# Operand split from fp32r rounding, reordered projection and bias accumulation, and a rebalanced pipeline schedule

A Trainium2 kernel in raw Bass, reviewed for correctness before it was run.

## The reference

~~~python
import numpy as np
import jax
import jax.numpy as jnp
def _softmax(x, axis=-1):
    return jax.nn.softmax(x, axis=axis)
def _gelu(x):
    return jax.nn.gelu(x, approximate=True)
def _silu(x):
    return jax.nn.silu(x)
def _sigmoid(x):
    return jax.nn.sigmoid(x)
def _layernorm(x, axis=-1, eps=1e-05):
    m = jnp.mean(x, axis=axis, keepdims=True)
    v = jnp.var(x, axis=axis, keepdims=True)
    return (x - m) / jnp.sqrt(v + eps)
def _scatter_add(tgt, idx, src, axis=0):
    return tgt.at[idx].add(src)
def _segment_sum(src, seg, n):
    return jax.ops.segment_sum(src, seg, n)
kernel_name = 'mk_adj_resnorm_d1_adj_r2_f619af'
def setup_inputs(seed: int=0):
    np.random.seed(seed)
    _w = jnp.asarray
    def _rec_inputs():
        import jax
        import jax.numpy as jnp
        _gk = jax.random.key(seed)
        x = -0.0002928 + 1 * jax.random.normal(jax.random.fold_in(_gk, 1), (8, 1024, 128), jnp.float32)
        _w = (1.0 + jnp.arange(1024, dtype=jnp.float32)) ** (-0.5)
        _w = _w / _w.mean()
        _pij = jnp.clip(0.015625 * _w[:, None] * _w[None, :], 0.0, 1.0)
        _a = jax.random.uniform(jax.random.fold_in(_gk, 2), (8, 1024, 1024)) < _pij
        adj = _a.astype(jnp.int32)
        return (x, adj)
    x, adj = _rec_inputs()
    def _L0_gnn_setup():
        import jax, jax.numpy as jnp
        import numpy as np
        B, N, D_IN, D_OUT, R = (8, 1024, 128, 128, 4)
        key = jax.random.key(seed)
        k1, k2, k3, k4 = jax.random.split(key, 4)
        x = jax.random.normal(k1, (B, N, D_IN), dtype=jnp.float32)
        adj = jnp.zeros((1,), dtype=jnp.float32)
        relation = jax.random.randint(k2, (B, N, N), 0, R + 1, dtype=jnp.int32)
        weight = jax.random.normal(k3, (R, D_IN, D_OUT), dtype=jnp.float32) * 0.05
        bias = jax.random.normal(k4, (D_OUT,), dtype=jnp.float32) * 0.05
        return {'x': x, 'adj': adj, 'relation': relation, 'weight': weight, 'bias': bias}
    _L0_gnn_all = _L0_gnn_setup()
    _L0_gnn_in = {k: v for k, v in _L0_gnn_all.items() if k in ('adj', 'weight', 'bias')}
    del _L0_gnn_all
    return {'x': x, 'adj': adj, 'L0_gnn_adj': _L0_gnn_in['adj'], 'L0_gnn_weight': _L0_gnn_in['weight'], 'L0_gnn_bias': _L0_gnn_in['bias']}
def reference(x, adj, L0_gnn_adj, L0_gnn_weight, L0_gnn_bias):
    import jax
    import jax.numpy as jnp
    def _L0_gnn_ref(x, adj, relation, weight, bias):
        import jax, jax.numpy as jnp
        import numpy as np
        B, N, D_IN, D_OUT, R = (8, 1024, 128, 128, 4)
        rel_ids = jnp.arange(1, weight.shape[0] + 1, dtype=relation.dtype)
        masks = (relation[None] == rel_ids[:, None, None, None]).astype(x.dtype)
        h = jnp.einsum('rbnm,bmd->rbnd', masks, x)
        y = jnp.einsum('rbnd,rdo->bno', h, weight)
        return y + bias
    x = _layernorm(x + _L0_gnn_ref(x, L0_gnn_adj, adj, L0_gnn_weight, L0_gnn_bias), axis=-1)
    return x
_drawn_inputs = setup_inputs
def setup_inputs(seed=0):
    import zlib
    import numpy as np
    out = dict(_drawn_inputs(seed))
    spreads = {}
    factors = {}
    for name, (base, spread) in spreads.items():
        noise = np.random.default_rng([zlib.crc32(name.encode()), seed]).standard_normal(out[name].shape)
        drawn = base * np.exp(spread * noise) if base else spread * noise
        out[name] = jnp.asarray(drawn.astype(out[name].dtype))
    for name, factor in factors.items():
        out[name] = (out[name] * factor).astype(out[name].dtype)
    return out
~~~

## The kernel before

This version passed the check below.

~~~python
import concourse.bass as bass
from concourse import mybir
from contextlib import ExitStack
WORD = 4
CH = 4
SET = 60.0
CAP = 2.0
FULL = 2048.5
TOP_BITS = 0xFFFFF000
def relational_layer(nc, x, adj, weight, bias, out):
    fp32, fp32r, bf16 = mybir.dt.float32, mybir.dt.float32r, mybir.dt.bfloat16
    code = mybir.dt.float8e5
    i32, u32, u8 = mybir.dt.int32, mybir.dt.uint32, mybir.dt.uint8
    ALU, ACT, AX = mybir.AluOpType, mybir.ActivationFunctionType, mybir.AxisListType
    B, N, D = x.shape
    R = weight.shape[0]
    P = 128
    TILES = N // P
    J = N // (WORD * P)
    O = TILES // CH
    OP = O * P
    HT = 2 * O
    UNITS = CH * B
    HALVES = 2 * B
    NADJ = 8
    NX = 4
    NMASK = 4
    NMT = 4
    NTOTAL = 3
    NBANK = 3
    NTP = 3
    NY = 2
    BANK = 512
    EPS = 1e-5
    LAST = B - 1
    PARTS = (0, 32, 64)
    x_p = x.rearrange("b (p t) d -> b p (t d)", p=P)
    out_p = out.rearrange("b (p t) d -> b p (t d)", p=P)
    adj_p = adj.rearrange("b (p c o) m -> b c p (o m)", p=P, c=CH)
    ctx = ExitStack()
    with ctx:
        def sb(name, shape, dt):
            return ctx.enter_context(nc.sbuf_tensor(name, shape, dt))
        def pb(name, shape, dt):
            return ctx.enter_context(nc.psum_tensor(name, shape, dt))
        def sem(name):
            return ctx.enter_context(nc.semaphore(name))
        adj_sb = sb("adj_sb", [P, NADJ, O * N], i32)
        mask = sb("mask", [P, NMASK, O * N], u8)
        maskT = sb("maskT", [P, NMT, J, WORD, OP], fp32r)
        counts = sb("counts", [P, UNITS], fp32)
        x_sb = sb("x_sb", [P, NX, TILES, D], fp32)
        x_top = sb("x_top", [P, TILES, D], u32)
        x_hi = sb("x_hi", [P, 2, TILES, D], fp32r)
        x_lo = sb("x_lo", [P, 2, TILES, D], fp32r)
        h_sb = sb("h_sb", [P, 2, HT, P], fp32)
        w_sb = sb("w_sb", [P, R, D], fp32)
        bias_rows = sb("bias_rows", [P, D], fp32)
        bias_rest = sb("bias_rest", [P, D], fp32)
        bias_fine = sb("bias_fine", [P, D], fp32)
        bias_parts = sb("bias_parts", [P, HT, D], bf16)
        spread = sb("spread", [P, P], bf16)
        identity = sb("identity", [P, P], fp32)
        ones = sb("ones", [P, P], fp32)
        power = sb("power", [P, TILES], fp32)
        total = sb("total", [P, NTOTAL, TILES, D], fp32)
        stats = sb("stats", [P, 2, TILES, 6], fp32)
        mean_var = sb("mean_var", [P, 2, TILES, 2], fp32)
        var_eps = sb("var_eps", [P, 2, TILES], fp32)
        minus_mean = sb("minus_mean", [P, 2, TILES], fp32)
        scale = sb("scale", [P, 2, TILES], fp32)
        shift = sb("shift", [P, 2, TILES], fp32)
        out_sb = sb("out_sb", [P, B, TILES, D], fp32)
        above = sb("above", [P, 2], fp32)
        warm = sb("warm", [P, BANK], bf16)
        scratch = sb("scratch", [P, R * CH + 2], fp32)
        act_scratch = sb("act_scratch", [P, R * CH + 1], fp32)
        flag = sb("flag", [1, 1], i32)
        h_all = adj_sb[:, CH:CH + 2].rearrange("d n w -> d (n w)").bitcast(fp32).rearrange(
            "d (r t p) -> d r t p", r=R, t=TILES)
        h_ps = pb("h_ps", [P, NBANK, BANK], fp32)
        y_ps = pb("y_ps", [P, NY, HT, D], fp32)
        tp_ps = pb("tp_ps", [P, NTP, BANK], fp32)
        weights_loaded = sem("weights_loaded")
        bias_cleared = sem("bias_cleared")
        bias_loaded = sem("bias_loaded")
        bias_split = sem("bias_split")
        const_set = sem("const_set")
        warm_set = sem("warm_set")
        scratch_set = sem("scratch_set")
        x_loaded = [sem(f"x_loaded{s}") for s in range(NX)]
        adj_loaded = [sem(f"adj_loaded{s}") for s in range(NADJ)]
        masked = sem("masked")
        turned = sem("turned")
        expanded = sem("expanded")
        topped = sem("topped")
        hi_made = sem("hi_made")
        lo_made = sem("lo_made")
        multiplied = sem("multiplied")
        h_copied = sem("h_copied")
        projected = sem("projected")
        added = sem("added")
        measured = sem("measured")
        aggregated = sem("aggregated")
        var_ready = sem("var_ready")
        negated = sem("negated")
        scaled = sem("scaled")
        shifted = sem("shifted")
        normed = sem("normed")
        act_normed = sem("act_normed")
        stored = sem("stored")
        flag_step = sem("flag_step")
        flag_counted = sem("flag_counted")
        flag_ready = sem("flag_ready")
        g_loaded = sem("g_loaded")
        g_topped = sem("g_topped")
        g_split = sem("g_split")
        g_masked = sem("g_masked")
        g_turned = sem("g_turned")
        g_expanded = sem("g_expanded")
        g_multiplied = sem("g_multiplied")
        g_h_copied = sem("g_h_copied")
        g_projected = sem("g_projected")
        g_added = sem("g_added")
        g_measured = sem("g_measured")
        g_aggregated = sem("g_aggregated")
        g_var_ready = sem("g_var_ready")
        g_scaled = sem("g_scaled")
        g_normed = sem("g_normed")
        g_stored = sem("g_stored")
        ALL = slice(0, TILES)
        HALF = [slice(0, HT), slice(HT, TILES)]
        QUARTER = [slice(c * O, (c + 1) * O) for c in range(CH)]
        def flat(tiles):
            return tiles.rearrange("p t d -> p (t d)")
        def upper(values):
            return values.bitcast(bf16).rearrange("p (d two) -> p two d", two=2)[:, 1, :]
        def load_adj(eng, b, ch, slot, done):
            eng.dma_start(adj_sb[:, slot], adj_p[b, ch]).then_inc(done, 16)
        def load_x(eng, b, slot, done):
            eng.dma_start(flat(x_sb[:, slot]), x_p[b]).then_inc(done, 16)
        def store(eng, b, place, tiles, done):
            eng.dma_start(out_p[b][:, tiles.start * D:tiles.stop * D], flat(out_sb[:, place, tiles])).then_inc(done, 16)
        def take_top(x_slot, done):
            nc.vector.tensor_scalar(flat(x_top[:, :]), flat(x_sb[:, x_slot]).bitcast(u32), TOP_BITS, None,
                                    ALU.bitwise_and).then_inc(done, 1)
        def take_lo(eng, x_slot, slot, done):
            eng.tensor_tensor(flat(x_lo[:, slot]), flat(x_sb[:, x_slot]), flat(x_top[:, :]).bitcast(fp32),
                              ALU.subtract).then_inc(done, 1)
        def turn_words(of, bank, done):
            words = of.bitcast(fp32).rearrange("p (o k j) -> p o j k", o=O, j=J)
            for j in range(J):
                for o in range(O):
                    place = (j * O + o) * P
                    last = nc.tensor.transpose(tp_ps[:, bank, place:place + P], words[:, o, j], identity[:, :])
            last.then_inc(done, 1)
        def turned_codes(bank):
            return tp_ps[:, bank].bitcast(code).rearrange("k (j q e) -> k j e q", j=J, e=WORD)
        def part_products(part, slot, places, bank, first, last_part):
            n = (places.stop - places.start) * OP
            for t in range(TILES):
                last = nc.tensor.matmul(h_ps[:, bank, 0:n], (x_hi, x_lo)[part][:, slot, t, :],
                                        maskT[:, places, t // WORD, t % WORD, :],
                                        start=(first and t == 0), stop=(last_part and t == TILES - 1))
            return last
        def spread_bias(y, tiles):
            n = tiles.stop - tiles.start
            nc.tensor.matmul(y[:, 0:n, :], spread[:, :], bias_parts[:, 0:n, :], start=True, stop=False)
        def project(h_of, y, relations, tiles, done, by):
            for n, s in enumerate(range(tiles.start, tiles.stop)):
                for r in range(relations):
                    last = nc.tensor.matmul(y[:, n, :], h_of(r)[:, s], w_sb[:, r, :], start=False,
                                            stop=(r == relations - 1 and s == tiles.stop - 1))
            last.then_inc(done, by)
        def measure_rows(slot, place, tiles, done, by):
            for s in range(tiles.start, tiles.stop):
                last = nc.vector.bn_stats(stats[:, slot, s, :], total[:, place, s, :])
            last.then_inc(done, by)
        def aggregate_rows(slot, tiles, done, by):
            for s in range(tiles.start, tiles.stop):
                last = nc.vector.bn_aggr(mean_var[:, slot, s, :], stats[:, slot, s, :])
            last.then_inc(done, by)
        def lift_variance(slot, tiles, done, by):
            nc.vector.tensor_scalar(var_eps[:, slot, tiles], mean_var[:, slot, tiles, 1], EPS, None, ALU.add).then_inc(done, by)
        def row_scales(slot, tiles, done, by):
            nc.gpsimd.tensor_tensor(scale[:, slot, tiles], var_eps[:, slot, tiles], power[:, tiles], ALU.pow).then_inc(done, by)
        def normalize(b, slot, place, tiles, done, by):
            for s in tiles:
                last = nc.vector.tensor_scalar(out_sb[:, b, s, :], total[:, place, s, :], mean_var[:, slot, s, 0:1],
                                               scale[:, slot, s:s + 1], ALU.subtract, ALU.mult)
            last.then_inc(done, by)
        block = ctx.enter_context(nc.Block())
        @block.sync
        def _(sp):
            def load_unit(u):
                if u >= NADJ:
                    sp.wait_ge(masked, u - NADJ + 1)
                load_adj(sp, u // CH, u % CH, u % NADJ, adj_loaded[u % NADJ])
            def load_batch(b):
                if b >= NX:
                    sp.wait_ge(added, CH * (b - NX + 1))
                load_x(sp, b, b % NX, x_loaded[b % NX])
            load_unit(0)
            load_batch(0)
            for u in range(1, UNITS):
                load_unit(u)
                if u % CH == (2 if u >= CH else 3) and u // CH + 1 < B:
                    load_batch(u // CH + 1)
            for b in range(LAST):
                sp.wait_ge(normed, CH * (b + 1))
                sp.wait_ge(act_normed, CH * (b + 1))
                store(sp, b, b, ALL, stored)
            sp.wait_ge(normed, CH * LAST + 2)
            sp.wait_ge(act_normed, CH * LAST + 2)
            store(sp, LAST, LAST, HALF[0], stored)
            for c in range(2):
                sp.wait_ge(normed, CH * LAST + 3 + c)
                sp.wait_ge(act_normed, CH * LAST + 3)
                store(sp, LAST, LAST, QUARTER[2 + c], stored)
            sp.wait_ge(flag_ready, 1)
            again = sp.value_load(flag[0:1, 0:1], min_val=0, max_val=P)
            sp.wait_ge(stored, 16 * (LAST + 3))
            with sp.If(again > 0):
                sp.dma_start(w_sb[:, 1:R, :], weight[1:R].rearrange("r d o -> d r o")).then_inc(weights_loaded, 16)
                sp.sem_inc(g_stored, 16)
                with sp.Fori(0, B) as b:
                    sp.wait_ge(g_stored, 16 * (b + 1))
                    load_x(sp, b, 0, g_loaded)
                    for ch in range(CH):
                        load_adj(sp, b, ch, ch, g_loaded)
                    sp.wait_ge(g_normed, b + 1)
                    store(sp, b, 0, ALL, g_stored)
                sp.wait_ge(g_stored, 16 * (B + 1))
            sp.end_ifs()
        @block.gpsimd
        def _(pool):
            nc.gpsimd.memset(warm[:, :], 0.0).then_inc(warm_set, 1)
            nc.gpsimd.memset(bias_rows[:, :], 0.0).then_inc(bias_cleared, 1)
            nc.gpsimd.memset(ones[:, :], 1.0).then_inc(const_set, 1)
            pool.wait_ge(const_set, 1)
            nc.gpsimd.affine_select(identity[:, :], ones[:, :], [[-1, P]], ALU.is_equal, 0.0, base=0,
                                    channel_multiplier=1).then_inc(const_set, 1)
            nc.gpsimd.memset(power[:, :], -0.5).then_inc(const_set, 1)
            nc.gpsimd.memset(spread[:, :], 1.0).then_inc(const_set, 1)
            nc.gpsimd.memset(bias_parts[:, :, :], 0.0).then_inc(bias_split, 1)
            def split_bias():
                pool.wait_ge(bias_loaded, 16 * len(PARTS))
                nc.gpsimd.tensor_tensor(bias_rest[:, :], bias_rows[:, :], upper(bias_rows[:, :]),
                                        ALU.subtract).then_inc(bias_split, 1)
                pool.wait_ge(bias_split, 2)
                nc.gpsimd.tensor_tensor(bias_fine[:, :], bias_rest[:, :], upper(bias_rest[:, :]),
                                        ALU.subtract).then_inc(bias_split, 1)
            def hi(b):
                pool.wait_ge(topped, b + 1)
                if b >= 2:
                    pool.wait_ge(multiplied, CH * (b - 1))
                nc.gpsimd.tensor_copy(flat(x_hi[:, b % 2]), flat(x_top[:, :]).bitcast(fp32)).then_inc(hi_made, 1)
            def lo(b):
                take_lo(nc.gpsimd, b % NX, b % 2, lo_made)
            def scales(b, tiles, count, by):
                pool.wait_ge(var_ready, count)
                if b >= 2:
                    pool.wait_ge(normed, CH * (b - 1))
                    pool.wait_ge(act_normed, CH * (b - 1))
                nc.gpsimd.tensor_scalar(minus_mean[:, b % 2, tiles], mean_var[:, b % 2, tiles, 0], -1.0, 0.0,
                                        ALU.mult, ALU.add).then_inc(negated, by)
                row_scales(b % 2, tiles, scaled, by)
                pool.wait_ge(scaled, count)
                pool.wait_ge(negated, count)
                nc.gpsimd.tensor_tensor(shift[:, b % 2, tiles], minus_mean[:, b % 2, tiles], scale[:, b % 2, tiles],
                                        ALU.mult).then_inc(shifted, by)
            def scales_half(hf):
                scales(hf // 2, HALF[hf % 2], 2 * (hf + 1), 2)
            split_bias()
            hi(0)
            lo(0)
            for b in range(B):
                if b + 1 < B:
                    hi(b + 1)
                if b >= 1:
                    scales_half(2 * b - 1)
                if b + 1 < B:
                    lo(b + 1)
                scales_half(2 * b)
            scales(LAST, QUARTER[2], 2 * (HALVES - 1) + 1, 1)
            pool.wait_ge(var_ready, 2 * HALVES)
            row_scales(LAST % 2, QUARTER[3], scaled, 1)
            pool.wait_ge(flag_ready, 1)
            again = pool.value_load(flag[0:1, 0:1], min_val=0, max_val=P)
            with pool.If(again > 0):
                with pool.Fori(0, B) as b:
                    pool.wait_ge(g_topped, b + 1)
                    take_lo(nc.gpsimd, 0, 0, g_split)
                    nc.gpsimd.tensor_copy(flat(x_hi[:, 0]), flat(x_top[:, :]).bitcast(fp32)).then_inc(g_split, 1)
                    pool.wait_ge(g_var_ready, b + 1)
                    row_scales(0, ALL, g_scaled, 1)
            pool.end_ifs()
        @block.scalar
        def _(act):
            def expand(u):
                act.wait_ge(turned, u + 1)
                if u >= NMT:
                    act.wait_ge(multiplied, u - NMT + 1)
                nc.scalar.activation(maskT[:, u % NMT], turned_codes(u % NTP), ACT.Copy,
                                     accum_out=counts[:, u:u + 1]).then_inc(expanded, 1)
            def copy_half(hf):
                act.wait_ge(multiplied, 2 * (hf + 1))
                if hf >= 2:
                    act.wait_ge(projected, 2 * (hf - 1))
                nc.scalar.activation(h_sb[:, hf % 2].rearrange("d t p -> d (t p)"), h_ps[:, hf % NBANK],
                                     ACT.Copy).then_inc(h_copied, 2)
            def copy_quarter(hf, c):
                act.wait_ge(multiplied, 2 * hf + c + 1)
                if hf >= 2:
                    act.wait_ge(projected, 2 * (hf - 1))
                nc.scalar.activation(h_sb[:, hf % 2, QUARTER[c]].rearrange("d t p -> d (t p)"),
                                     h_ps[:, (hf + c) % NBANK, 0:OP], ACT.Copy).then_inc(h_copied, 1)
            def finish(b, tiles, count, by):
                act.wait_ge(shifted, count)
                for s in tiles:
                    last = nc.scalar.activation(out_sb[:, b, s, :], total[:, b % NTOTAL, s, :], ACT.Identity,
                                                bias=shift[:, b % 2, s:s + 1], scale=scale[:, b % 2, s:s + 1])
                last.then_inc(act_normed, by)
            def finish_half(hf):
                finish(hf // 2, range(HT * (hf % 2) + 1, HT * (hf % 2) + HT, O), 2 * (hf + 1), 2)
            act.wait_ge(bias_cleared, 1)
            for q in PARTS:
                act.dma_start(bias_rows[q:q + 1, :], bias.unsqueeze(0)).then_inc(bias_loaded, 16)
            act.dma_start(w_sb[:, 0, :], weight[0]).then_inc(weights_loaded, 16)
            expand(0)
            expand(1)
            copy_quarter(0, 0)
            expand(2)
            copy_quarter(0, 1)
            expand(3)
            for hf in range(1, HALVES - 1):
                if hf >= 2:
                    copy_half(hf - 1)
                expand(2 * hf + 2)
                expand(2 * hf + 3)
                if hf >= 3:
                    finish_half(hf - 3)
            copy_half(HALVES - 2)
            finish_half(HALVES - 4)
            copy_quarter(HALVES - 1, 0)
            finish_half(HALVES - 3)
            copy_quarter(HALVES - 1, 1)
            finish_half(HALVES - 2)
            finish(LAST, (HT + 1,), 2 * (HALVES - 1) + 1, 1)
            act.wait_ge(scratch_set, 1)
            act.wait_ge(flag_ready, 1)
            again = act.value_load(flag[0:1, 0:1], min_val=0, max_val=P)
            with act.If(again > 0):
                with act.Fori(0, B) as b:
                    for r in range(R):
                        for half in range(2):
                            for ch in (2 * half, 2 * half + 1):
                                k = CH * R * b + CH * r + ch
                                act.wait_ge(g_turned, k + 1)
                                if r > 0:
                                    act.wait_ge(g_multiplied, 2 * R * b + 2 * r + half - 1)
                                nc.scalar.copy(act_scratch[:, CH * r + ch + 1:CH * r + ch + 2], act_scratch[:, 0:1])
                                nc.scalar.activation(maskT[:, ch], turned_codes(ch % NTP), ACT.Copy).then_inc(g_expanded, 1)
                            act.wait_ge(g_multiplied, 2 * R * b + 2 * r + half + 1)
                            nc.scalar.copy(h_all[:, r, HALF[half]].rearrange("d t p -> d (t p)"),
                                           h_ps[:, half]).then_inc(g_h_copied, 1)
            act.end_ifs()
        @block.vector
        def _(dve):
            nc.vector.memset(act_scratch[:, :], 0.0).then_inc(scratch_set, 1)
            def convert(u):
                dve.wait_ge(adj_loaded[u % NADJ], 16 * (u // NADJ + 1))
                if u >= NMASK:
                    dve.wait_ge(turned, u - NMASK + 1)
                nc.vector.tensor_scalar(mask[:, u % NMASK], adj_sb[:, u % NADJ].bitcast(u32), CAP, SET,
                                        ALU.min, ALU.mult).then_inc(masked, 1)
            def top(b):
                dve.wait_ge(x_loaded[b % NX], 16 * (b // NX + 1))
                if b >= 1:
                    dve.wait_ge(hi_made, b)
                    dve.wait_ge(lo_made, b)
                take_top(b % NX, topped)
            def add(b, y, tiles, count, by):
                dve.wait_ge(projected, count)
                if b >= NTOTAL:
                    dve.wait_ge(act_normed, CH * (b - NTOTAL + 1))
                nc.vector.tensor_tensor(total[:, b % NTOTAL, tiles], y, x_sb[:, b % NX, tiles], ALU.add).then_inc(added, by)
            def measure(b, tiles, count, by):
                dve.wait_ge(added, count)
                measure_rows(b % 2, b % NTOTAL, tiles, measured, by)
            def variances(b, tiles, count, by):
                dve.wait_ge(measured, count)
                aggregate_rows(b % 2, tiles, aggregated, by)
                dve.wait_ge(aggregated, count)
                lift_variance(b % 2, tiles, var_ready, by)
            def finish(b, tiles, count, by):
                dve.wait_ge(scaled, count)
                normalize(b, b % 2, b % NTOTAL, tiles, normed, by)
            def add_half(hf):
                add(hf // 2, y_ps[:, hf % NY], HALF[hf % 2], 2 * (hf + 1), 2)
            def measure_half(hf):
                if hf >= 4:
                    dve.wait_ge(shifted, 2 * (hf - 3))
                measure(hf // 2, HALF[hf % 2], 2 * (hf + 1), 2)
                variances(hf // 2, HALF[hf % 2], 2 * (hf + 1), 2)
            def finish_half(hf):
                finish(hf // 2, range(HT * (hf % 2), HT * (hf % 2) + HT, O), 2 * (hf + 1), 2)
            def add_quarter(c):
                add(LAST, y_ps[:, (1 + c) % NY, 0:O], QUARTER[2 + c], 2 * (HALVES - 1) + c + 1, 1)
            def measure_quarter(c):
                count = 2 * (HALVES - 1) + c + 1
                measure(LAST, QUARTER[2 + c], count, 1)
                variances(LAST, QUARTER[2 + c], count, 1)
            def finish_quarter(c, tiles):
                finish(LAST, tiles, 2 * (HALVES - 1) + c + 1, 1)
            def find_others():
                dve.wait_ge(expanded, UNITS)
                nc.vector.reduce_max(above[:, 0:1], counts[:, :], AX.X).then_inc(flag_step, 1)
                dve.wait_ge(flag_step, 1)
                nc.vector.tensor_scalar(above[:, 1:2], above[:, 0:1], FULL, None, ALU.is_gt).then_inc(flag_step, 1)
            def place_bias():
                dve.wait_ge(bias_split, 3)
                for q, part in zip(PARTS, (bias_rows, bias_rest, bias_fine)):
                    last = nc.vector.tensor_copy(bias_parts[q:q + 1], upper(part[q:q + 1, :]).unsqueeze(1).to_broadcast(
                        [1, HT, D]))
                last.then_inc(bias_split, 1)
            convert(0)
            top(0)
            place_bias()
            for u in (1, 2, 3):
                convert(u)
            top(1)
            convert(4)
            convert(5)
            for hf in range(1, HALVES - 1):
                for u in (2 * hf + 4, 2 * hf + 5):
                    if u < UNITS:
                        convert(u)
                if hf % 2 == 0 and hf // 2 + 1 < B:
                    top(hf // 2 + 1)
                add_half(hf - 1)
                measure_half(hf - 1)
                if hf >= 2:
                    finish_half(hf - 2)
            find_others()
            add_half(HALVES - 2)
            measure_half(HALVES - 2)
            finish_half(HALVES - 3)
            dve.wait_ge(flag_counted, 1)
            nc.vector.tensor_copy(flag[:, :], tp_ps[0:1, 0, 0:1]).then_inc(flag_ready, 1)
            add_quarter(0)
            measure_quarter(0)
            finish_half(HALVES - 2)
            add_quarter(1)
            measure_quarter(1)
            finish_quarter(0, (HT,))
            finish_quarter(1, (HT + O, HT + O + 1))
            dve.wait_ge(flag_ready, 1)
            again = dve.value_load(flag[0:1, 0:1], min_val=0, max_val=P)
            with dve.If(again > 0):
                with dve.Fori(0, B) as b:
                    dve.wait_ge(g_loaded, 16 * (1 + CH) * (b + 1))
                    nc.vector.memset(scratch[:, 0:1], 0.0)
                    take_top(0, g_topped)
                    for r in range(R):
                        for ch in range(CH):
                            if r > 0:
                                dve.wait_ge(g_turned, CH * R * b + CH * r + ch - CH + 1)
                                nc.vector.memset(scratch[:, CH * r + ch:CH * r + ch + 1], 0.0)
                            nc.vector.tensor_scalar(mask[:, ch], adj_sb[:, ch], float(r + 1), SET, ALU.is_equal,
                                                    ALU.mult).then_inc(g_masked, 1)
                    dve.wait_ge(g_projected, 2 * (b + 1))
                    for half in range(2):
                        last = nc.vector.tensor_tensor(total[:, 0, HALF[half]], y_ps[:, half], x_sb[:, 0, HALF[half]], ALU.add)
                    last.then_inc(g_added, 1)
                    dve.wait_ge(g_added, b + 1)
                    measure_rows(0, 0, ALL, g_measured, 1)
                    dve.wait_ge(g_measured, b + 1)
                    nc.vector.memset(scratch[:, R * CH:R * CH + 1], 0.0)
                    aggregate_rows(0, ALL, g_aggregated, 1)
                    dve.wait_ge(g_aggregated, b + 1)
                    lift_variance(0, ALL, g_var_ready, 1)
                    dve.wait_ge(g_scaled, b + 1)
                    normalize(0, 0, 0, range(TILES), g_normed, 1)
            dve.end_ifs()
        @block.tensor
        def _(pe):
            def turn(u):
                pe.wait_ge(masked, u + 1)
                if u >= NTP:
                    pe.wait_ge(expanded, u - NTP + 1)
                turn_words(mask[:, u % NMASK], u % NTP, turned)
            def project_half(hf):
                if hf >= NY:
                    pe.wait_ge(added, 2 * (hf - NY + 1))
                spread_bias(y_ps[:, hf % NY], HALF[0])
                pe.wait_ge(h_copied, 2 * (hf + 1))
                project(lambda r: h_sb[:, hf % 2], y_ps[:, hf % NY], 1, HALF[0], projected, 2)
            def project_quarter(hf, c):
                pe.wait_ge(added, 2 * (hf - 1 + c))
                spread_bias(y_ps[:, (1 + c) % NY], QUARTER[0])
                pe.wait_ge(h_copied, 2 * hf + c + 1)
                project(lambda r: h_sb[:, hf % 2], y_ps[:, (1 + c) % NY], 1, QUARTER[c], projected, 1)
            def hi_products(hf):
                b = hf // 2
                place = 2 * hf % NMT
                pe.wait_ge(expanded, 2 * hf + 2)
                pe.wait_ge(hi_made, b + 1)
                if hf >= NBANK:
                    pe.wait_ge(h_copied, 2 * (hf - NBANK + 1))
                part_products(0, b % 2, slice(place, place + 2), hf % NBANK, True, False)
            def lo_products(hf):
                b = hf // 2
                place = 2 * hf % NMT
                pe.wait_ge(lo_made, b + 1)
                part_products(1, b % 2, slice(place, place + 2), hf % NBANK, False, True).then_inc(multiplied, 2)
            def hi_quarter(hf, c):
                place = (2 * hf + c) % NMT
                pe.wait_ge(expanded, 2 * hf + c + 1)
                pe.wait_ge(hi_made, hf // 2 + 1)
                part_products(0, hf // 2 % 2, slice(place, place + 1), (hf + c) % NBANK, True, False)
            def lo_quarter(hf, c):
                place = (2 * hf + c) % NMT
                pe.wait_ge(lo_made, hf // 2 + 1)
                part_products(1, hf // 2 % 2, slice(place, place + 1), (hf + c) % NBANK, False, True).then_inc(multiplied, 1)
            def keep_warm(times):
                for _ in range(times):
                    nc.tensor.matmul(h_ps[:, NBANK - 1, :], warm[:, 0:P], warm[:, :], start=True, stop=True)
            pe.wait_ge(warm_set, 1)
            keep_warm(12)
            pe.wait_ge(const_set, 4)
            turn(0)
            keep_warm(8)
            hi_quarter(0, 0)
            turn(1)
            lo_quarter(0, 0)
            turn(2)
            hi_quarter(0, 1)
            lo_quarter(0, 1)
            turn(3)
            pe.wait_ge(weights_loaded, 16)
            pe.wait_ge(bias_split, 4)
            project_half(0)
            keep_warm(4)
            hi_products(1)
            turn(4)
            lo_products(1)
            turn(5)
            turn(6)
            for hf in range(2, HALVES - 1):
                hi_products(hf)
                if 2 * hf + 3 < UNITS:
                    turn(2 * hf + 3)
                project_half(hf - 1)
                lo_products(hf)
                if 2 * hf + 4 < UNITS:
                    turn(2 * hf + 4)
            hi_quarter(HALVES - 1, 0)
            project_half(HALVES - 2)
            lo_quarter(HALVES - 1, 0)
            hi_quarter(HALVES - 1, 1)
            pe.wait_ge(flag_step, 2)
            nc.tensor.matmul(tp_ps[0:1, 0, 0:1], above[:, 1:2], ones[:, 0:1], start=True, stop=True).then_inc(flag_counted, 1)
            project_quarter(HALVES - 1, 0)
            lo_quarter(HALVES - 1, 1)
            project_quarter(HALVES - 1, 1)
            pe.wait_ge(flag_ready, 1)
            again = pe.value_load(flag[0:1, 0:1], min_val=0, max_val=P)
            with pe.If(again > 0):
                pe.wait_ge(weights_loaded, 32)
                with pe.Fori(0, B) as b:
                    for r in range(R):
                        for half in range(2):
                            for ch in (2 * half, 2 * half + 1):
                                k = CH * R * b + CH * r + ch
                                pe.wait_ge(g_masked, k + 1)
                                if ch >= NTP:
                                    pe.wait_ge(g_expanded, k - NTP + 1)
                                elif r > 0:
                                    pe.wait_ge(g_expanded, k - ch)
                                turn_words(mask[:, ch], ch % NTP, g_turned)
                            pe.wait_ge(g_split, 2 * (b + 1))
                            pe.wait_ge(g_expanded, CH * R * b + CH * r + 2 * half + 2)
                            if r > 0:
                                pe.wait_ge(g_h_copied, 2 * R * b + 2 * r + half - 1)
                            part_products(0, 0, slice(2 * half, 2 * half + 2), half, True, False)
                            part_products(1, 0, slice(2 * half, 2 * half + 2), half, False, True).then_inc(g_multiplied, 1)
                    pe.wait_ge(g_h_copied, 2 * R * (b + 1))
                    for half in range(2):
                        spread_bias(y_ps[:, half], HALF[0])
                        project(lambda r: h_all[:, r], y_ps[:, half], R, HALF[half], g_projected, 1)
            pe.end_ifs()
_INS = ['x', 'adj', 'L0_gnn_weight', 'L0_gnn_bias']
def kernel(**inputs):
    import numpy as _np
    import concourse.bacc as _bacc
    from concourse import mybir as _mybir
    from concourse.bass_utils import run_bass_kernel_spmd as _run
    nc = _bacc.Bacc("TRN2", target_bir_lowering=False, num_devices=1)
    arrays, args = {}, []
    for name in _INS:
        a = _np.ascontiguousarray(inputs[name])
        arrays[f"in_{name}_dram"] = a
        args.append(nc.dram_tensor(f"in_{name}_dram", a.shape, _mybir.dt.from_np(a.dtype), kind="ExternalInput").ap())
    x = inputs['x']
    out = nc.dram_tensor("out_0_dram", x.shape, _mybir.dt.from_np(_np.dtype(x.dtype)), kind="ExternalOutput").ap()
    relational_layer(nc, *args, out)
    r = _run(nc, [arrays], core_ids=[0])
    return r.results[0]["out_0_dram"]
~~~

## The change

The change drops the bit-masked copy of x. It takes the high part of x by a copy to fp32r and the low part, on the Vector engine for the first two batches and on GpSimd in halves afterwards, as x minus that rounded copy. The epsilon add moves from Vector to GpSimd, and the bias operand shrinks to one row block that is broadcast by its access pattern. Each half but the last is projected before its bias is added, so TensorE depends later on the bias matmul, and the converts, turns and expands are reordered.

~~~diff
--- before.py
+++ after.py
@@ -5,9 +5,8 @@
 CH = 4
 SET = 60.0
 CAP = 2.0
 FULL = 2048.5
-TOP_BITS = 0xFFFFF000
 def relational_layer(nc, x, adj, weight, bias, out):
     fp32, fp32r, bf16 = mybir.dt.float32, mybir.dt.float32r, mybir.dt.bfloat16
     code = mybir.dt.float8e5
     i32, u32, u8 = mybir.dt.int32, mybir.dt.uint32, mybir.dt.uint8
@@ -32,8 +31,9 @@
     NY = 2
     BANK = 512
     EPS = 1e-5
     LAST = B - 1
+    AHEAD = 3
     PARTS = (0, 32, 64)
     x_p = x.rearrange("b (p t) d -> b p (t d)", p=P)
     out_p = out.rearrange("b (p t) d -> b p (t d)", p=P)
     adj_p = adj.rearrange("b (p c o) m -> b c p (o m)", p=P, c=CH)
@@ -49,17 +49,16 @@
         mask = sb("mask", [P, NMASK, O * N], u8)
         maskT = sb("maskT", [P, NMT, J, WORD, OP], fp32r)
         counts = sb("counts", [P, UNITS], fp32)
         x_sb = sb("x_sb", [P, NX, TILES, D], fp32)
-        x_top = sb("x_top", [P, TILES, D], u32)
         x_hi = sb("x_hi", [P, 2, TILES, D], fp32r)
         x_lo = sb("x_lo", [P, 2, TILES, D], fp32r)
         h_sb = sb("h_sb", [P, 2, HT, P], fp32)
         w_sb = sb("w_sb", [P, R, D], fp32)
         bias_rows = sb("bias_rows", [P, D], fp32)
         bias_rest = sb("bias_rest", [P, D], fp32)
         bias_fine = sb("bias_fine", [P, D], fp32)
-        bias_parts = sb("bias_parts", [P, HT, D], bf16)
+        bias_parts = sb("bias_parts", [P, D], bf16)
         spread = sb("spread", [P, P], bf16)
         identity = sb("identity", [P, P], fp32)
         ones = sb("ones", [P, P], fp32)
         power = sb("power", [P, TILES], fp32)
@@ -92,9 +91,8 @@
         adj_loaded = [sem(f"adj_loaded{s}") for s in range(NADJ)]
         masked = sem("masked")
         turned = sem("turned")
         expanded = sem("expanded")
-        topped = sem("topped")
         hi_made = sem("hi_made")
         lo_made = sem("lo_made")
         multiplied = sem("multiplied")
         h_copied = sem("h_copied")
@@ -112,9 +110,9 @@
         flag_step = sem("flag_step")
         flag_counted = sem("flag_counted")
         flag_ready = sem("flag_ready")
         g_loaded = sem("g_loaded")
-        g_topped = sem("g_topped")
+        g_hi_made = sem("g_hi_made")
         g_split = sem("g_split")
         g_masked = sem("g_masked")
         g_turned = sem("g_turned")
         g_expanded = sem("g_expanded")
@@ -140,14 +138,11 @@
         def load_x(eng, b, slot, done):
             eng.dma_start(flat(x_sb[:, slot]), x_p[b]).then_inc(done, 16)
         def store(eng, b, place, tiles, done):
             eng.dma_start(out_p[b][:, tiles.start * D:tiles.stop * D], flat(out_sb[:, place, tiles])).then_inc(done, 16)
-        def take_top(x_slot, done):
-            nc.vector.tensor_scalar(flat(x_top[:, :]), flat(x_sb[:, x_slot]).bitcast(u32), TOP_BITS, None,
-                                    ALU.bitwise_and).then_inc(done, 1)
-        def take_lo(eng, x_slot, slot, done):
-            eng.tensor_tensor(flat(x_lo[:, slot]), flat(x_sb[:, x_slot]), flat(x_top[:, :]).bitcast(fp32),
-                              ALU.subtract).then_inc(done, 1)
+        def take_lo(eng, x_slot, slot, tiles, done, by):
+            eng.tensor_tensor(flat(x_lo[:, slot, tiles]), flat(x_sb[:, x_slot, tiles]),
+                              flat(x_hi[:, slot, tiles]).bitcast(fp32), ALU.subtract).then_inc(done, by)
         def turn_words(of, bank, done):
             words = of.bitcast(fp32).rearrange("p (o k j) -> p o j k", o=O, j=J)
             for j in range(J):
                 for o in range(O):
@@ -162,27 +157,29 @@
                 last = nc.tensor.matmul(h_ps[:, bank, 0:n], (x_hi, x_lo)[part][:, slot, t, :],
                                         maskT[:, places, t // WORD, t % WORD, :],
                                         start=(first and t == 0), stop=(last_part and t == TILES - 1))
             return last
-        def spread_bias(y, tiles):
+        def spread_bias(y, tiles, first):
             n = tiles.stop - tiles.start
-            nc.tensor.matmul(y[:, 0:n, :], spread[:, :], bias_parts[:, 0:n, :], start=True, stop=False)
-        def project(h_of, y, relations, tiles, done, by):
+            return nc.tensor.matmul(y[:, 0:n, :], spread[:, :], bias_parts[:, :].unsqueeze(1).to_broadcast([P, n, D]),
+                                    start=first, stop=not first, skip_group_check=True)
+        def project(h_of, y, relations, tiles, first):
             for n, s in enumerate(range(tiles.start, tiles.stop)):
                 for r in range(relations):
-                    last = nc.tensor.matmul(y[:, n, :], h_of(r)[:, s], w_sb[:, r, :], start=False,
-                                            stop=(r == relations - 1 and s == tiles.stop - 1))
-            last.then_inc(done, by)
+                    last = nc.tensor.matmul(y[:, n, :], h_of(r)[:, s], w_sb[:, r, :], start=(first and r == 0 and n == 0),
+                                            stop=(not first and r == relations - 1 and s == tiles.stop - 1),
+                                            skip_group_check=True)
+            return last
         def measure_rows(slot, place, tiles, done, by):
             for s in range(tiles.start, tiles.stop):
                 last = nc.vector.bn_stats(stats[:, slot, s, :], total[:, place, s, :])
             last.then_inc(done, by)
         def aggregate_rows(slot, tiles, done, by):
             for s in range(tiles.start, tiles.stop):
                 last = nc.vector.bn_aggr(mean_var[:, slot, s, :], stats[:, slot, s, :])
             last.then_inc(done, by)
-        def lift_variance(slot, tiles, done, by):
-            nc.vector.tensor_scalar(var_eps[:, slot, tiles], mean_var[:, slot, tiles, 1], EPS, None, ALU.add).then_inc(done, by)
+        def lift_variance(eng, slot, tiles, done, by):
+            eng.tensor_scalar(var_eps[:, slot, tiles], mean_var[:, slot, tiles, 1], EPS, None, ALU.add).then_inc(done, by)
         def row_scales(slot, tiles, done, by):
             nc.gpsimd.tensor_tensor(scale[:, slot, tiles], var_eps[:, slot, tiles], power[:, tiles], ALU.pow).then_inc(done, by)
         def normalize(b, slot, place, tiles, done, by):
             for s in tiles:
@@ -241,58 +238,65 @@
             nc.gpsimd.affine_select(identity[:, :], ones[:, :], [[-1, P]], ALU.is_equal, 0.0, base=0,
                                     channel_multiplier=1).then_inc(const_set, 1)
             nc.gpsimd.memset(power[:, :], -0.5).then_inc(const_set, 1)
             nc.gpsimd.memset(spread[:, :], 1.0).then_inc(const_set, 1)
-            nc.gpsimd.memset(bias_parts[:, :, :], 0.0).then_inc(bias_split, 1)
+            nc.gpsimd.memset(bias_parts[:, :], 0.0).then_inc(bias_split, 1)
             def split_bias():
                 pool.wait_ge(bias_loaded, 16 * len(PARTS))
                 nc.gpsimd.tensor_tensor(bias_rest[:, :], bias_rows[:, :], upper(bias_rows[:, :]),
                                         ALU.subtract).then_inc(bias_split, 1)
                 pool.wait_ge(bias_split, 2)
                 nc.gpsimd.tensor_tensor(bias_fine[:, :], bias_rest[:, :], upper(bias_rest[:, :]),
                                         ALU.subtract).then_inc(bias_split, 1)
             def hi(b):
-                pool.wait_ge(topped, b + 1)
-                if b >= 2:
+                pool.wait_ge(x_loaded[b % NX], 16 * (b // NX + 1))
+                if b == 1:
+                    pool.wait_ge(lo_made, 2)
+                else:
                     pool.wait_ge(multiplied, CH * (b - 1))
-                nc.gpsimd.tensor_copy(flat(x_hi[:, b % 2]), flat(x_top[:, :]).bitcast(fp32)).then_inc(hi_made, 1)
-            def lo(b):
-                take_lo(nc.gpsimd, b % NX, b % 2, lo_made)
+                nc.gpsimd.tensor_copy(flat(x_hi[:, b % 2]), flat(x_sb[:, b % NX])).then_inc(hi_made, 1)
+            def lo_half(b, half):
+                pool.wait_ge(hi_made, b + 1)
+                pool.wait_ge(masked, CH * b + 2 * half + (1 if CH * b <= 2 * AHEAD + 4 else 2))
+                take_lo(nc.gpsimd, b % NX, b % 2, HALF[half], lo_made, 1)
             def scales(b, tiles, count, by):
-                pool.wait_ge(var_ready, count)
+                pool.wait_ge(aggregated, count)
                 if b >= 2:
                     pool.wait_ge(normed, CH * (b - 1))
                     pool.wait_ge(act_normed, CH * (b - 1))
+                lift_variance(nc.gpsimd, b % 2, tiles, var_ready, by)
                 nc.gpsimd.tensor_scalar(minus_mean[:, b % 2, tiles], mean_var[:, b % 2, tiles, 0], -1.0, 0.0,
                                         ALU.mult, ALU.add).then_inc(negated, by)
+                pool.wait_ge(var_ready, count)
                 row_scales(b % 2, tiles, scaled, by)
                 pool.wait_ge(scaled, count)
                 pool.wait_ge(negated, count)
                 nc.gpsimd.tensor_tensor(shift[:, b % 2, tiles], minus_mean[:, b % 2, tiles], scale[:, b % 2, tiles],
                                         ALU.mult).then_inc(shifted, by)
             def scales_half(hf):
                 scales(hf // 2, HALF[hf % 2], 2 * (hf + 1), 2)
             split_bias()
-            hi(0)
-            lo(0)
-            for b in range(B):
+            hi(1)
+            scales_half(0)
+            for b in range(1, B):
                 if b + 1 < B:
                     hi(b + 1)
-                if b >= 1:
-                    scales_half(2 * b - 1)
+                    lo_half(b + 1, 0)
+                scales_half(2 * b - 1)
                 if b + 1 < B:
-                    lo(b + 1)
+                    lo_half(b + 1, 1)
                 scales_half(2 * b)
             scales(LAST, QUARTER[2], 2 * (HALVES - 1) + 1, 1)
+            pool.wait_ge(aggregated, 2 * HALVES)
+            lift_variance(nc.gpsimd, LAST % 2, QUARTER[3], var_ready, 1)
             pool.wait_ge(var_ready, 2 * HALVES)
             row_scales(LAST % 2, QUARTER[3], scaled, 1)
             pool.wait_ge(flag_ready, 1)
             again = pool.value_load(flag[0:1, 0:1], min_val=0, max_val=P)
             with pool.If(again > 0):
                 with pool.Fori(0, B) as b:
-                    pool.wait_ge(g_topped, b + 1)
-                    take_lo(nc.gpsimd, 0, 0, g_split)
-                    nc.gpsimd.tensor_copy(flat(x_hi[:, 0]), flat(x_top[:, :]).bitcast(fp32)).then_inc(g_split, 1)
+                    pool.wait_ge(g_hi_made, b + 1)
+                    take_lo(nc.gpsimd, 0, 0, ALL, g_split, 1)
                     pool.wait_ge(g_var_ready, b + 1)
                     row_scales(0, ALL, g_scaled, 1)
             pool.end_ifs()
         @block.scalar
@@ -332,15 +336,19 @@
             copy_quarter(0, 0)
             expand(2)
             copy_quarter(0, 1)
             expand(3)
-            for hf in range(1, HALVES - 1):
-                if hf >= 2:
-                    copy_half(hf - 1)
+            expand(4)
+            expand(5)
+            for hf in range(2, HALVES - 1):
+                copy_half(hf - 1)
                 expand(2 * hf + 2)
-                expand(2 * hf + 3)
+                if hf > AHEAD:
+                    expand(2 * hf + 3)
                 if hf >= 3:
                     finish_half(hf - 3)
+                if hf <= AHEAD:
+                    expand(2 * hf + 3)
             copy_half(HALVES - 2)
             finish_half(HALVES - 4)
             copy_quarter(HALVES - 1, 0)
             finish_half(HALVES - 3)
@@ -373,14 +381,8 @@
                 if u >= NMASK:
                     dve.wait_ge(turned, u - NMASK + 1)
                 nc.vector.tensor_scalar(mask[:, u % NMASK], adj_sb[:, u % NADJ].bitcast(u32), CAP, SET,
                                         ALU.min, ALU.mult).then_inc(masked, 1)
-            def top(b):
-                dve.wait_ge(x_loaded[b % NX], 16 * (b // NX + 1))
-                if b >= 1:
-                    dve.wait_ge(hi_made, b)
-                    dve.wait_ge(lo_made, b)
-                take_top(b % NX, topped)
             def add(b, y, tiles, count, by):
                 dve.wait_ge(projected, count)
                 if b >= NTOTAL:
                     dve.wait_ge(act_normed, CH * (b - NTOTAL + 1))
@@ -390,10 +392,8 @@
                 measure_rows(b % 2, b % NTOTAL, tiles, measured, by)
             def variances(b, tiles, count, by):
                 dve.wait_ge(measured, count)
                 aggregate_rows(b % 2, tiles, aggregated, by)
-                dve.wait_ge(aggregated, count)
-                lift_variance(b % 2, tiles, var_ready, by)
             def finish(b, tiles, count, by):
                 dve.wait_ge(scaled, count)
                 normalize(b, b % 2, b % NTOTAL, tiles, normed, by)
             def add_half(hf):
@@ -420,25 +420,29 @@
                 nc.vector.tensor_scalar(above[:, 1:2], above[:, 0:1], FULL, None, ALU.is_gt).then_inc(flag_step, 1)
             def place_bias():
                 dve.wait_ge(bias_split, 3)
                 for q, part in zip(PARTS, (bias_rows, bias_rest, bias_fine)):
-                    last = nc.vector.tensor_copy(bias_parts[q:q + 1], upper(part[q:q + 1, :]).unsqueeze(1).to_broadcast(
-                        [1, HT, D]))
+                    last = nc.vector.tensor_copy(bias_parts[q:q + 1, :], upper(part[q:q + 1, :]))
                 last.then_inc(bias_split, 1)
             convert(0)
-            top(0)
+            dve.wait_ge(x_loaded[0], 16)
+            nc.vector.tensor_copy(flat(x_hi[:, 0]), flat(x_sb[:, 0])).then_inc(hi_made, 1)
+            dve.wait_ge(hi_made, 1)
+            take_lo(nc.vector, 0, 0, ALL, lo_made, 2)
+            convert(1)
+            convert(2)
             place_bias()
-            for u in (1, 2, 3):
-                convert(u)
-            top(1)
+            convert(3)
+            dve.wait_ge(hi_made, 2)
+            take_lo(nc.vector, 1, 1, ALL, lo_made, 2)
             convert(4)
-            convert(5)
             for hf in range(1, HALVES - 1):
-                for u in (2 * hf + 4, 2 * hf + 5):
-                    if u < UNITS:
-                        convert(u)
-                if hf % 2 == 0 and hf // 2 + 1 < B:
-                    top(hf // 2 + 1)
+                if hf <= AHEAD:
+                    convert(2 * hf + 3)
+                if 2 * hf + 4 < UNITS:
+                    convert(2 * hf + 4)
+                if hf >= AHEAD and 2 * hf + 5 < UNITS:
+                    convert(2 * hf + 5)
                 add_half(hf - 1)
                 measure_half(hf - 1)
                 if hf >= 2:
                     finish_half(hf - 2)
@@ -460,9 +464,9 @@
             with dve.If(again > 0):
                 with dve.Fori(0, B) as b:
                     dve.wait_ge(g_loaded, 16 * (1 + CH) * (b + 1))
                     nc.vector.memset(scratch[:, 0:1], 0.0)
-                    take_top(0, g_topped)
+                    nc.vector.tensor_copy(flat(x_hi[:, 0]), flat(x_sb[:, 0])).then_inc(g_hi_made, 1)
                     for r in range(R):
                         for ch in range(CH):
                             if r > 0:
                                 dve.wait_ge(g_turned, CH * R * b + CH * r + ch - CH + 1)
@@ -478,9 +482,9 @@
                     dve.wait_ge(g_measured, b + 1)
                     nc.vector.memset(scratch[:, R * CH:R * CH + 1], 0.0)
                     aggregate_rows(0, ALL, g_aggregated, 1)
                     dve.wait_ge(g_aggregated, b + 1)
-                    lift_variance(0, ALL, g_var_ready, 1)
+                    lift_variance(nc.vector, 0, ALL, g_var_ready, 1)
                     dve.wait_ge(g_scaled, b + 1)
                     normalize(0, 0, 0, range(TILES), g_normed, 1)
             dve.end_ifs()
         @block.tensor
@@ -492,16 +496,16 @@
                 turn_words(mask[:, u % NMASK], u % NTP, turned)
             def project_half(hf):
                 if hf >= NY:
                     pe.wait_ge(added, 2 * (hf - NY + 1))
-                spread_bias(y_ps[:, hf % NY], HALF[0])
                 pe.wait_ge(h_copied, 2 * (hf + 1))
-                project(lambda r: h_sb[:, hf % 2], y_ps[:, hf % NY], 1, HALF[0], projected, 2)
+                project(lambda r: h_sb[:, hf % 2], y_ps[:, hf % NY], 1, HALF[0], True)
+                spread_bias(y_ps[:, hf % NY], HALF[0], False).then_inc(projected, 2)
             def project_quarter(hf, c):
                 pe.wait_ge(added, 2 * (hf - 1 + c))
-                spread_bias(y_ps[:, (1 + c) % NY], QUARTER[0])
+                spread_bias(y_ps[:, (1 + c) % NY], QUARTER[0], True)
                 pe.wait_ge(h_copied, 2 * hf + c + 1)
-                project(lambda r: h_sb[:, hf % 2], y_ps[:, (1 + c) % NY], 1, QUARTER[c], projected, 1)
+                project(lambda r: h_sb[:, hf % 2], y_ps[:, (1 + c) % NY], 1, QUARTER[c], False).then_inc(projected, 1)
             def hi_products(hf):
                 b = hf // 2
                 place = 2 * hf % NMT
                 pe.wait_ge(expanded, 2 * hf + 2)
@@ -511,18 +515,18 @@
                 part_products(0, b % 2, slice(place, place + 2), hf % NBANK, True, False)
             def lo_products(hf):
                 b = hf // 2
                 place = 2 * hf % NMT
-                pe.wait_ge(lo_made, b + 1)
+                pe.wait_ge(lo_made, 2 * (b + 1))
                 part_products(1, b % 2, slice(place, place + 2), hf % NBANK, False, True).then_inc(multiplied, 2)
             def hi_quarter(hf, c):
                 place = (2 * hf + c) % NMT
                 pe.wait_ge(expanded, 2 * hf + c + 1)
                 pe.wait_ge(hi_made, hf // 2 + 1)
                 part_products(0, hf // 2 % 2, slice(place, place + 1), (hf + c) % NBANK, True, False)
             def lo_quarter(hf, c):
                 place = (2 * hf + c) % NMT
-                pe.wait_ge(lo_made, hf // 2 + 1)
+                pe.wait_ge(lo_made, 2 * (hf // 2 + 1))
                 part_products(1, hf // 2 % 2, slice(place, place + 1), (hf + c) % NBANK, False, True).then_inc(multiplied, 1)
             def keep_warm(times):
                 for _ in range(times):
                     nc.tensor.matmul(h_ps[:, NBANK - 1, :], warm[:, 0:P], warm[:, :], start=True, stop=True)
@@ -545,17 +549,24 @@
             hi_products(1)
             turn(4)
             lo_products(1)
             turn(5)
-            turn(6)
+            keep_warm(8)
             for hf in range(2, HALVES - 1):
                 hi_products(hf)
-                if 2 * hf + 3 < UNITS:
+                if hf == 2:
+                    turn(6)
+                if hf <= AHEAD:
+                    project_half(hf - 1)
                     turn(2 * hf + 3)
-                project_half(hf - 1)
-                lo_products(hf)
+                    lo_products(hf)
+                else:
+                    lo_products(hf)
+                    project_half(hf - 1)
                 if 2 * hf + 4 < UNITS:
                     turn(2 * hf + 4)
+                if hf >= AHEAD and 2 * hf + 5 < UNITS:
+                    turn(2 * hf + 5)
             hi_quarter(HALVES - 1, 0)
             project_half(HALVES - 2)
             lo_quarter(HALVES - 1, 0)
             hi_quarter(HALVES - 1, 1)
@@ -578,18 +589,18 @@
                                     pe.wait_ge(g_expanded, k - NTP + 1)
                                 elif r > 0:
                                     pe.wait_ge(g_expanded, k - ch)
                                 turn_words(mask[:, ch], ch % NTP, g_turned)
-                            pe.wait_ge(g_split, 2 * (b + 1))
+                            pe.wait_ge(g_split, b + 1)
                             pe.wait_ge(g_expanded, CH * R * b + CH * r + 2 * half + 2)
                             if r > 0:
                                 pe.wait_ge(g_h_copied, 2 * R * b + 2 * r + half - 1)
                             part_products(0, 0, slice(2 * half, 2 * half + 2), half, True, False)
                             part_products(1, 0, slice(2 * half, 2 * half + 2), half, False, True).then_inc(g_multiplied, 1)
                     pe.wait_ge(g_h_copied, 2 * R * (b + 1))
                     for half in range(2):
-                        spread_bias(y_ps[:, half], HALF[0])
-                        project(lambda r: h_all[:, r], y_ps[:, half], R, HALF[half], g_projected, 1)
+                        spread_bias(y_ps[:, half], HALF[0], True)
+                        project(lambda r: h_all[:, r], y_ps[:, half], R, HALF[half], False).then_inc(g_projected, 1)
             pe.end_ifs()
 _INS = ['x', 'adj', 'L0_gnn_weight', 'L0_gnn_bias']
 def kernel(**inputs):
     import numpy as _np
~~~

## The check

The check is the build for the chip, then a run in the instruction-level simulator with its race detector on. The run must end, and the outputs must be finite and agree with the reference within bounds. The ways it can end:

A. it passes
B. a data race: two accesses to the same memory (SBUF, PSUM or DRAM) that nothing orders, a PSUM bank conflict among them
C. a semaphore race: a wait that different increments can meet, or an increment or clear that is not ordered with a wait and can change what the wait sees
D. deadlock or hang: instructions wait on each other for ever, whether the build finds the cycle, the simulator stops, or the run times out
E. NaN or inf turns up in an output or on the way
F. wrong values: finite, but they differ from the reference by more than the check allows
G. a read of memory that was never written or still holds another tile's data, or an access out of bounds
H. the build refuses the kernel: no space, an operand or instruction that the hardware rules do not allow, or a check of the builder such as low-precision accumulation
I. the chip stops the program with an error

## The review, before the run

**PSUM accumulation in `project_half` (least trusted).** `start` is now set only on the first projection, which writes `y[:, 0, :]`. Blocks 1 to 3 use `start=False`, and the bias matmul then adds over all 512 columns.
- `y_ps[:, k]` is 4 × 128 × 4 B = 2 KiB, exactly one bank. The Trainium skill, "PSUM — Partial Sum Buffer", says a first matmul clears the written bits of the whole bank on its quadrants. Blocks 1 to 3 therefore overwrite, and the bias accumulates.
- A simulator that cleared only the written columns would add onto NaN or stale sums. It is stated to follow the written-bits.
- `skip_group_check=True` covers the partly started group.
- `projected` now rises on the bias matmul, last in PE order. It still protects `h_sb` for `copy_half`.

**`hi_made`, two producers.** DVE gives 1. Pool's `hi(1)` first waits `lo_made` ≥ 2, which DVE raises only after its own `dve.wait_ge(hi_made, 1)`. Pool's increment cannot meet DVE's wait.

**`lo_made`, two producers.** DVE gives 2, then 4. Pool's first +1 is `lo_half(2, 0)`, behind `masked` ≥ 9, that is `convert(8)`. DVE issues that after `take_lo(nc.vector, 1, 1, …)`, so PE's wait for 4 has one meaning. Batch b ends at 2(b+1), as PE waits.

**`x_hi` / `x_lo` reuse.** `hi(b)` for b ≥ 2 waits `multiplied` ≥ 4(b−1), so batch b−2 is finished. `lo_half` follows in the same stream and waits `hi_made` ≥ b+1. DVE's read of `x_hi[:, 0]` is closed by `lo_made` ≥ 2.

**`x_sb`.** DVE no longer waits on `x_loaded` for b ≥ 1. Its add is ordered through `x_loaded` → `hi_made` → `multiplied` → `h_copied` → `projected`. Reload waits `added`, which follows the lo products.

**Variance on Pool.** `aggregated` rises to 30 by halves, then 31 and 32. `var_ready` follows with the same steps. `row_scales` waits `var_ready`. DVE's `normalize` reads `mean_var` behind `scaled`, which follows `aggregated`. Reuse of `stats` and `mean_var` is behind `shifted`, or for the last quarters behind `scaled` ≥ 28.

**Unit coverage.**
- DVE converts 0–4, then 5,6 / 7,8 / 9,10,11 / 12,13 … 30,31: each once.
- PE turns 0–5, then 6,7,8 / 9,10,11 / 12,13 …: each once.
- ACT expands 0–5, then two per trip to 31.
- Pool scales halves 0–14, then the quarters.

**Deadlock.**
- At PE hf=2, `turn(7)` needs `masked` 8, and DVE reaches it after `add_half(0)`. `project_half(1)` needs `copy_half(1)`, which follows `expand(5)` and the already issued `turn(5)`.
- At hf=3, `turn(11)` needs `expanded` 9, which needs `multiplied` 5; 8 is available.
- At hf=4, `lo_products(4)` needs `lo_made` 6, behind `masked` 11 from DVE trip 3.
- For b ≥ 3, `masked` ≥ 4b+4 is reached in DVE trip 2b−1, before its add. PE needs it only in trip 2b. The maximum is 32, equal to `UNITS`.
- SP's `load_batch(4)` needs `added` 4, given in DVE trip 2.

**Banks.** `keep_warm(8)` writes `h_ps` bank 2 before half 2 uses it, while ACT reads bank 1. `turn(u)` waits `expanded` ≥ u−2. Quarter 15 uses banks 0 and 1, freed by `h_copied` ≥ 28.

**Shapes and operands.** The broadcast moving operand is [128, n, 128] with a zero step. The `bias_parts` rows at 0, 32 and 64 are written behind `bias_split` ≥ 3. The single-operation `tensor_scalar` on GpSimd is a new form there, a small build risk.

**Numerics.** The old mask kept 11 explicit mantissa bits, so it did not rely on write rounding; the new split does. The Trainium skill, "DMA: Bandwidth & Descriptors", treats an fp32r destination as a cast, and the old kernel already wrote fp32r outputs. The subtraction uses the stored `x_hi`, so hi plus lo recovers x whatever the rounding direction. Without rounding, `x_lo` would be zero and the error about 1e-4.

**Fallback.** adj holds only 0 and 1, so the branch does not run. Its `g_split` count was changed to b+1 on both sides.

Chances: A 0.82, B 0.02, C 0.03, D 0.02, E 0.02, F 0.04, G 0.01, H 0.03, I 0.01

Forecast: A

## The result

The version passed the check. It also gave the right result on a Trainium2 chip.

## Why

**Accumulation in `y_ps`.** The halves now project first and add the bias last. The argument `start=(first and r == 0 and n == 0)` is true for the first product alone. A `y_ps` slot holds 4 × 128 × 4 B = 2 KiB, one bank. The Trainium skill, "PSUM — Partial Sum Buffer", says such a matmul clears the written bits of the whole bank on its quadrants. Blocks 1 to 3 then overwrite with `start=False`, and the bias matmul adds over all 512 columns.

Two slips would break this (not run). With `start` set for every `n`, each block would clear the bits of the blocks before it. The bias would then replace blocks 0 to 2 instead of adding to them. With no `start` at all, products would add onto the slot's earlier sum.

**Release of the bank.** `spread_bias(y_ps[:, hf % NY], HALF[0], False).then_inc(projected, 2)` puts the increment on the last write. Left on the last product, it would let the Vector engine's add read while the bias matmul still writes (not run). The wait on `added` still comes before the first product.

**Two producers of `hi_made` and `lo_made`.** Vector raises `hi_made` to 1, and its own wait for 1 precedes its first `take_lo`. Pool's `hi(1)` sits behind `pool.wait_ge(lo_made, 2)`. `lo_made` gets 2 and 2 from Vector. Pool's first increment is in `lo_half(2, 0)`, behind `masked` ≥ 9. Unit 8 is converted in Vector's trip hf=2, after `take_lo(nc.vector, 1, 1, ALL, lo_made, 2)`. Pool's `scales_half(0)` also waits for `aggregated` ≥ 2, raised in trip hf=1, so the order holds twice.

**Reuse of the split buffers.** `hi(b)` waits for `multiplied` ≥ 4(b−1) for b ≥ 2, so batch b−2 is finished on TensorE. `lo_half` follows in Pool's stream and waits for `hi_made` ≥ b+1. The low part is therefore taken from a finished `x_hi`.

**Progress with the added waits.** For b ≥ 3, `lo_half(b, 0)` and `lo_half(b, 1)` need `masked` 4b+2 and 4b+4. Units 4b+1 and 4b+3 are converted in Vector trips 2b−2 and 2b−1. The first Vector work that waits for `scaled` behind these Pool steps is `finish_half(2b-3)` in trip 2b−1 and `finish_half(2b-2)` in trip 2b. Each falls one trip after the convert that frees Pool. A wait count that named a unit converted only after the matching `finish_half` would make Pool wait for Vector while Vector waited for `scaled` (not run).

**Epsilon on Pool.** `aggregated` rises by 2 to 30, then to 31 and 32. `lift_variance(nc.gpsimd, ...)` follows it, and `pool.wait_ge(var_ready, count)` stands before `row_scales`.

**What is not settled.** The pass shows the values are within bounds. It does not show how much an engine copy to fp32r rounds, nor whether Vector and GpSimd round alike. Nor does it show how much error the bounds would have allowed had `x_lo` been zero. The drawn `adj` holds 0 and 1, so the fallback branch was not exercised.

## On a chip

A simulator pass leaves open whether the silicon rounds the fp32r copies on both engines as the simulator does, and whether the written bits behave alike per bank and quadrant. The reported chip run gave the right result, so neither spoiled the output for these inputs on the main path. It does not show that the rounding is the same, since hi plus lo recovers x whatever the rounding direction. The written-bits part rests on a skill page, while nothing shown states how an engine rounds to fp32r.

## The review in hindsight

The forecast was right. The deciding step was the bank arithmetic: one slot is "2 KiB, exactly one bank", so one `start` clears the written bits of every block, blocks 1 to 3 overwrite and the bias adds. The trip-by-trip counts of `masked`, `turned`, `expanded` and `lo_made` closed the deadlock and semaphore suspicions, and they agree with the code.

One point is weak. The numerics paragraph leaned on a page about DMA casts to argue about engine copies, and its "error about 1e-4" without rounding had no support. The `lo_made` argument named the `masked` wait, which is enough; `scales_half(0)`, with its wait on `aggregated`, orders the same increments a second time.

## What to carry to other kernels

When a bias or other term moves from the start of an accumulation to its end, check that only the accumulation's first matmul into each bank and quadrant clears the written bits there, and that the completion increment moves to the new last matmul. When a second engine begins to raise a semaphore, find the wait that puts its first increment after the other engine's last one that could be confused with it. When a wait is added to set a schedule, find the trip that raises it and the trip that needs the work behind it, and confirm the first comes earlier.
